# A change to a kernel

A Trainium2 kernel in raw Bass. Each change is traced through the code before it is run; then its result is given, and at the end why.

## The inputs

From the reference program:

~~~python
kernel_name = 'mk_xattn_ffn_d2_seqx_r8_6b820c'
~~~

The reference program's inputs, by name, type and shape:

~~~text
x: float32 [8, 128, 128]
ctx_1024: float32 [8, 128, 128]
mask_BxS2_bk0: bool [8, 128]
L0_xattn_ln_x_w: float32 [128]
L0_xattn_ln_x_b: float32 [128]
L0_xattn_ln_l_w: float32 [128]
L0_xattn_ln_l_b: float32 [128]
L0_xattn_Wq: float32 [128, 512]
L0_xattn_Wkv: float32 [128, 1024]
L0_xattn_q_scale: float32 [64]
L0_xattn_k_scale: float32 [64]
L0_xattn_Wo: float32 [512, 128]
L0_xattn_ln_o_w: float32 [128]
L0_xattn_ln_o_b: float32 [128]
L0_ffn_qweights: int32 [6, 128, 128]
L0_ffn_scales: float32 [6, 128, 8]
L0_ffn_biases: float32 [6, 128]
L0_ffn_lora_a: float32 [6, 32, 128]
L0_ffn_lora_b: float32 [6, 128, 32]
L0_ffn_ln_gamma: float32 [3, 128]
L0_ffn_ln_beta: float32 [3, 128]
L1_xattn_W_qa: float32 [8, 128, 128]
L1_xattn_b_qa: float32 [8, 128]
L1_xattn_W_ka: float32 [8, 128, 128]
L1_xattn_b_ka: float32 [8, 128]
L1_xattn_W_va: float32 [8, 128, 128]
L1_xattn_b_va: float32 [8, 128]
L1_xattn_W_qt: float32 [8, 128, 128]
L1_xattn_b_qt: float32 [8, 128]
L1_xattn_W_kt: float32 [8, 128, 128]
L1_xattn_b_kt: float32 [8, 128]
L1_xattn_W_vt: float32 [8, 128, 128]
L1_xattn_b_vt: float32 [8, 128]
L1_xattn_W_o: float32 [8, 128, 128]
L1_xattn_b_o: float32 [8, 128]
L1_xattn_W_ffn: float32 [8, 128, 128]
L1_xattn_b_ffn: float32 [8, 128]
L1_xattn_gamma: float32 [8, 128]
L1_xattn_beta: float32 [8, 128]
L1_xattn_gating_factor: float32 [8]
L1_ffn_w_gate: float32 [352, 128]
L1_ffn_w_up: float32 [352, 128]
L1_ffn_w_down: float32 [128, 352]
~~~

## The kernel

This version passes the check below. Parts that the changes do not touch are left out, as marked.

~~~python
import math
from contextlib import ExitStack
import numpy as np
import concourse.bass as bass
from concourse import mybir
from concourse.alu_op_type import AluOpType as ALU
F32, F32R, BF16 = mybir.dt.float32, mybir.dt.float32r, mybir.dt.bfloat16
ACT = mybir.ActivationFunctionType
AX = mybir.AxisListType
P = 128
B = 8
D = 128
H = 8
DH0 = 64
DH1 = D // H
# ... lines 16 to 40 left out
def build(nc, x, ctx, mask, wq, wkv, wo, qweights, qscales, lora_a, lora_b, vecs, ropebias, w1, gating,
          w_gate, w_up, w_down, consts, out):
    es = ExitStack()
    with es:
# ... lines 45 to 56 left out
        ident = cst[:, C_ID:C_ID + P]
# ... lines 58 to 62 left out
        x_rows = sb("x_rows", [P, B, D])
        c_rows = sb("c_rows", [P, B, D])
        wq_s = sb("wq_s", [P, H * DH0])
        wkv_s = sb("wkv_s", [P, 2 * H * DH0])
        wo_s = sb("wo_s", [P, PAIRS, D])
# ... lines 68 to 73 left out
        bc = sb("bc", [P, 10, P])
        BC_B1, BC_LNOW, BC_LNOB, BC_BVA, BC_BO, BC_BFFN = 0, 3, 4, 5, 7, 8
# ... lines 76 to 85 left out
        cn = sb("cn", [P, 2, D])
        xl = sb("xl", [P, 2, D])
# ... lines 88 to 109 left out
        y_rows = sb("y_rows", [P, B, D])
        qw_i = qkn[0][:, :, :].rearrange("p a b -> p (a b)")[:, 0:NLIN * D].bitcast(mybir.dt.int32)\
            .rearrange("p (l d) -> p l d", l=NLIN)
        qw_s = sb("qw_s", [P, NLIN, D // GROUP])
# ... lines 114 to 116 left out
        lbT = sb("lbT", [RANK, NLIN, D])
        wffn = sb("wffn", [P, NLIN, D])
        w1_s = qkn[1][:, :, :].rearrange("p a b -> p (a b)")[:, 0:8 * D].rearrange("p (m d) -> p m d", m=8)
        w1T = sb("w1T", [P, 8, D])
        w1rot = sb("w1rot", [P, 4, D])
        gate = sb("gate", [P, 1])
        NWG = 6 * D + FF
# ... lines 124 to 126 left out
        wdT = sb("wdT", [P, 3, D])
# ... lines 128 to 130 left out
        hT = big1[:, 0:1024]
# ... lines 132 to 137 left out
        rows_n = big1[:, 6144:7168].rearrange("p (b d) -> p b d", b=B)
# ... lines 139 to 160 left out
        R = [pb(f"ring{i}", 512) for i in range(2)]
        S = [pb(f"scores{c}", 1024) for c in range(2)]
        O = [pb(f"outs{i}", 512) for i in range(2)]
        banks = [R[0][:, :], R[1][:, :], S[0][:, 0:512], S[0][:, 512:1024], S[1][:, 0:512],
                 S[1][:, 512:1024], O[0][:, :], O[1][:, :]]
        ld = {n: sem(f"ld_{n}") for n in ("cst", "ctx", "x", "vec", "bc", "mask", "wkv", "wq", "wo", "ffn",
                                          "lora", "w1", "fp4")}
        stored = sem("stored")
        vchain = sem("vchain")
# ... lines 170 to 224 left out
        rows_ready = sem("rows_ready")
# ... lines 226 to 233 left out
        hrows_ps = sem("hrows_ps")
        x2_ready = sem("x2_ready")
# ... lines 236 to 240 left out
        rope_sum = sem("rope_sum")
# ... lines 242 to 267 left out
        def _(sp):
# ... lines 269 to 274 left out
            sp.dma_start(x_rows[:, :, :], x_src).then_inc(ld["x"], 16)
# ... lines 276 to 289 left out
            for t in range(B):
                sp.wait_ge(out_rdy, t + 1)
                sp.dma_start(out[t, :, :], x_rows[:, t, :]).then_inc(stored, 16)
            sp.wait_ge(stored, 16 * B)
        @block.gpsimd
        def _(pool):
# ... lines 296 to 312 left out
            def scale_qk(t, par):
                pool.wait_ge(A.xposed, count(t - 2, 2, 3))
                nc.gpsimd.tensor_tensor(
                    qkn[par][:, :, :].rearrange("p k (h d) -> p (k h) d", d=DH0),
                    raw[:, t, :, :].rearrange("p k (h d) -> p (k h) d", d=DH0),
                    rn[:, t, :].unsqueeze(2).broadcast_to([P, 3 * H, DH0]), ALU.mult).then_inc(A.input_ready, 1)
# ... lines 319 to 326 left out
            pool.wait_ge(ld["bc"], 64)
            nc.gpsimd.tensor_tensor(x_rows[:, :, :], x_rows[:, :, :],
                                    bc[:, BC_LNOB, :].unsqueeze(1).broadcast_to([P, B, P]), ALU.add)\
# ... lines 330 to 348 left out
            nc.gpsimd.memset(w4[FF - 2 * P:P, 0:6 * D].rearrange("p (k c i) -> p k c i", k=2, c=3)[:, :, 2, :], 0.0)\
# ... lines 350 to 372 left out
            def stage_q(t, par, k):
                pool.wait_ge(C.shifted, count(t - 2, 1, 2))
                kind = 2 * k + 1
                nc.gpsimd.tensor_tensor(
                    qblk[par][kind].rearrange("p (h n) -> p h n", h=H),
                    q_hl[:, kind, bass.ds(t * P, P)].unsqueeze(1).broadcast_to([P, H, P]),
                    headmask.unsqueeze(2).broadcast_to([P, H, P]), ALU.mult).then_inc(q_lower, 1)
# ... lines 380 to 393 left out
            pool.wait_ge(rows_ready, 2)
            nc.gpsimd.tensor_tensor(x3b, rows_n, bc[:, BC_BO, :].unsqueeze(1).broadcast_to([P, B, P]), ALU.add)\
# ... lines 396 to 420 left out
        def _(act):
# ... lines 422 to 426 left out
            for k, (row, n) in enumerate(((R_BIAS, 1), (R_BIAS + 2, 1), (R_BIAS + 4, 1), (R_LNOW, 6))):
                act.dma_start(bc[:, k:k + n, :], vecs[row:row + n, :].partition_broadcast(P)).then_inc(ld["bc"], 16)
# ... lines 429 to 436 left out
            def save_v(t, half):
                act.wait_ge(projected, count(t, (1, 4)[half], 5))
                nc.scalar.activation(
                    v0[:, t, half, 0:H * V0].rearrange("p (h n) -> p h n", n=V0)[:, :, 0:DH0],
                    banks[(3, 6)[half]].rearrange("p (h d) -> p h d", d=DH0), ACT.Copy).then_inc(v_saved, 1)
# ... lines 442 to 458 left out
            nc.scalar.activation(w1T[:, QA:KT, :], banks[2][:, 0:3 * D], ACT.Copy)
            nc.scalar.activation(w1T[:, KT, :], banks[2][:, 3 * D:4 * D], ACT.Copy, scale=gate[:, :])
            nc.scalar.activation(w1T[:, VA:WF + 1, :], banks[3], ACT.Copy).then_inc(prep_a, 1)
            act.wait_ge(prep_ps, 3)
            nc.scalar.activation(lbT[:, 0:4, :], banks[6][0:RANK, :], ACT.Copy)
            nc.scalar.activation(lbT[:, 4:6, :], banks[7][0:RANK, 0:2 * D], ACT.Copy).then_inc(prep_a, 1)
# ... lines 465 to 472 left out
            def hi_k(t, par, half):
                act.wait_ge(A.xposed, count(t, 1 + half, 3))
                act.wait_ge(A.shifted, count(t - 2, 1, 2))
                nc.scalar.activation(kT_hi[par][:, :, half * P:(half + 1) * P],
                                     R[1 - half][:, :].rearrange("p (k n) -> p k n", n=P), ACT.Copy,
                                     scale=kscol[:, :]).then_inc(A.hi_ready, 1)
            def hi_q(t, par):
                act.wait_ge(A.xposed, count(t, 0, 3))
                for e in range(2):
                    rows = slice(64 * e, 64 * e + 64)
                    last = nc.scalar.activation(qz_hi[par][rows, :, e, :],
                                                R[0][rows, :].rearrange("p (k n) -> p k n", n=P), ACT.Copy)
# ... lines 485 to 489 left out
            def outT(a, t, cols):
                act.wait_ge(a.oT_ps, count(t))
                act.wait_ge(a.y_ps, count(t - 1))
                nc.scalar.activation(oT[:, 0:cols // P, :], R[1][:, 0:cols], ACT.Copy).then_inc(a.oT_ready, 1)
            def save_y(t):
                act.wait_ge(A.y_ps, count(t))
                nc.scalar.activation(y_rows[:, t, :], R[1][:, 0:D], ACT.Copy).then_inc(A.y_ready, 1)
# ... lines 497 to 509 left out
            nc.scalar.activation(wffn[:, 0:4, :], banks[4], ACT.Copy)
            nc.scalar.activation(wffn[:, 4:6, :], banks[5][:, 0:2 * D], ACT.Copy).then_inc(prep_a, 1)
# ... lines 512 to 514 left out
            attend0(0, 0, False, True)
            with act.Fori(0, B // 2 - 1) as i:
                attend0(2 * i + 1, 1, True, True)
                attend0(2 * i + 2, 0, True, True)
            attend0(B - 1, 1, True, False)
            outT(A, B - 1, 512)
            save_y(B - 1)
            def hidden_transposed(g):
                for t in (2 * g, 2 * g + 1):
                    act.wait_ge(hqT_ps, t + 1)
                    if t >= 2:
                        act.wait_ge(dn_ps, t - 1)
                    nc.scalar.activation(hqT[t % 2][:, 0:2 * P], R[t % 2][:, 0:2 * P], ACT.Copy)
                    nc.scalar.activation(hqT[t % 2][0:CW[2], 2 * P:3 * P], R[t % 2][0:CW[2], 2 * P:3 * P],
                                         ACT.Copy).then_inc(hqT_rdy, 1)
            def rows_transposed(n, dst, scale=1.0, bias=0.0):
                act.wait_ge(rowsT_ps, n)
                for g in range(2):
                    last = nc.scalar.activation(dst[:, g * 512:(g + 1) * 512], R[g][:, :], ACT.Identity, bias=bias,
                                                scale=scale)
                last.then_inc(rowsT, 1)
            def upper(n):
                w, g = ROTATIONS[n]
                act.wait_ge(rope_sum, n + 1)
                src = rope_t[n // 4][2 * (n % 2)]
                if w in (KA, KT):
                    m = (KA, KT).index(w)
                    dst = k_hl[:, 4 * g:4 * g + 4, 2 * m, :]
                    nc.scalar.activation(dst.bitcast(F32R), src.rearrange("p (b n) -> p b n", n=P), ACT.Copy)
                    nc.scalar.activation(k_bf[:, m, g * 512:(g + 1) * 512], src, ACT.Copy).then_inc(rope_hi, 1)
                else:
                    nc.scalar.activation(q_hl[:, 2 * (QA, QT).index(w), g * 512:(g + 1) * 512].bitcast(F32R), src,
                                         ACT.Copy).then_inc(rope_hi, 1)
            act.wait_ge(ctxT_ps, 1)
            for g in range(2):
                last = nc.scalar.activation(ctxT[:, g * 512:(g + 1) * 512], banks[2 + g], ACT.Copy)
            last.then_inc(ctxT_rdy, 1)
            rows_transposed(1, hT)
            for blk in range(3):
                for g in range(2):
                    n = 2 * blk + g + 1
                    act.wait_ge(upT_ps, n)
                    nc.scalar.activation(gT[g], banks[4 + g], ACT.Gelu, bias=vcol[:, R_BETA + blk:R_BETA + blk + 1],
                                         scale=vcol[:, R_GAMMA + blk:R_GAMMA + blk + 1]).then_inc(gelu, 1)
                for g in range(2):
                    act.wait_ge(down_ps, 2 * blk + g + 1)
                    nc.scalar.activation(hT[:, g * 512:(g + 1) * 512], banks[6 + g], ACT.Identity,
                                         bias=vcol[:, R_BIAS + 2 * blk + 1:R_BIAS + 2 * blk + 2]).then_inc(h_ready, 1)
                upper(blk)
# ... lines 564 to 569 stand in the diff
            for k in range(2):
                for c, width in enumerate(CW):
                    nc.scalar.activation(wguT[:, k, c * P:c * P + width], banks[2 + k][:, c * P:c * P + width], ACT.Copy)
            for c, width in enumerate(CW):
                last = nc.scalar.activation(wdT[0:width, c, :], R[0][0:width, c * P:(c + 1) * P], ACT.Copy)
            last.then_inc(w4T_rdy, 1)
            def narrow_q(t, par, k):
                act.wait_ge(C.scored, count(t - 2, 3, 4))
                act.wait_ge(q_spread, count(t, k, 2))
                nc.scalar.activation(q_bf[par][:, k, :, :].rearrange("p h n -> p (h n)"),
                                     qblk[par][2 * k].bitcast(F32), ACT.Copy).then_inc(q_narrow, 1)
            def transposed_z(t, par):
                act.wait_ge(C.oT_ps, count(t + 1))
                act.wait_ge(zff_ps, count(t - 2))
                nc.scalar.activation(zT[par], R[1][:, P:2 * P], ACT.Identity, bias=vcol[:, R_B1:R_B1 + 1],
                                     scale=vcol[:, R_G1:R_G1 + 1]).then_inc(zT_ready, 1)
            def attend1(t, par, behind, more):
                if more >= 1:
                    narrow_q(t + 1, 1 - par, 1)
                exponentials(C, t, 0, 0.0)
                if behind >= 2:
                    transposed_z(t - 2, par)
                if behind >= 1:
                    outT(C, t - 1, P)
                exponentials(C, t, 1, 0.0)
                if more >= 2:
                    narrow_q(t + 2, par, 0)
            narrow_q(0, 0, 0)
            narrow_q(0, 0, 1)
            upper(6)
            narrow_q(1, 1, 0)
            upper(7)
            attend1(0, 0, 0, 2)
            attend1(1, 1, 1, 2)
            with act.Fori(1, B // 2 - 1) as i:
                attend1(2 * i, 0, 2, 2)
                attend1(2 * i + 1, 1, 2, 2)
            attend1(B - 2, 0, 2, 1)
            attend1(B - 1, 1, 2, 0)
            def rows_quantized(g):
                act.wait_ge(xqT_ps, g + 1)
                nc.scalar.activation(xqT[g], R[g][:, :], ACT.Copy).then_inc(xqT_rdy, 1)
            def silus(t):
                act.wait_ge(gu_ps, t + 1)
                nc.scalar.activation(sil[t % 2], banks[2 + 2 * (t % 2)][:, 0:FF], ACT.Silu).then_inc(silu, 1)
            rows_quantized(0)
            transposed_z(B - 2, 0)
# ... lines 617 to 634 left out
        def _(dve):
# ... lines 636 to 642 left out
            nc.vector.tensor_copy(ident_bf[:, :], ident)
# ... lines 644 to 646 left out
            nc.vector.tensor_scalar(mask_f[:, :], mask_u8[:, :], MASKED, -MASKED, ALU.mult, ALU.add)
            dve.wait_ge(zeroed, 1)
            nc.vector.tensor_scalar(maskrow[0:1, :, 0:P], maskr_u8[:, :].rearrange("o (b t) -> o b t", b=B),
                                    MASKED, -MASKED, ALU.mult, ALU.add)
# ... lines 651 to 669 left out
            nc.vector.tensor_scalar(vpe[:, 0:B], mv[:, 0:B, 1], EPS, None, ALU.add).then_inc(statd, 1)
            dve.wait_ge(prep_a, 1)
            link(nc.vector.tensor_scalar(gate[:, :], gate[:, :], 1.0, None, ALU.add))
            nc.vector.reciprocal(gate[:, :], gate[:, :]).then_inc(prep_v, 1)
            dve.wait_ge(ld["x"], 16)
            for t in range(B, 2 * B):
                last = nc.vector.bn_stats(stat[:, t, :], x_rows[:, t - B, :])
# ... lines 677 to 680 left out
            nc.vector.tensor_scalar(vpe[:, B:2 * B], mv[:, B:2 * B, 1], 1.0 + EPS, EPS * EPS, ALU.mult, ALU.add)\
                .then_inc(statd, 1)
            dve.wait_ge(ld["ffn"], 32)
            link(nc.vector.tensor_scalar(w_deq, qw_i, 1.0 / 7.5, -1.0, ALU.mult, ALU.add))
            nc.vector.tensor_tensor(w_deq.rearrange("p l (g c) -> p (l g) c", c=GROUP),
                                    w_deq.rearrange("p l (g c) -> p (l g) c", c=GROUP),
                                    qw_s[:, :, :].rearrange("p l g -> p (l g)").unsqueeze(2)
                                    .broadcast_to([P, NLIN * D // GROUP, GROUP]), ALU.mult).then_inc(prep_v, 1)
# ... lines 689 to 696 left out
            def normalize(t, par):
# ... lines 698 to 700 left out
                nc.vector.tensor_scalar(xl[:, par, :], x_rows[:, t, :], mv[:, t + B, 0:1], rstd[:, bass.ds(t + B, 1)],
                                        ALU.subtract, ALU.mult).then_inc(ln_ready, 1)
            def save_qk(t, k):
                dve.wait_ge(squared, count(t, k, 3))
                nc.vector.tensor_copy(raw[:, t, k, :], banks[(2, 4, 5)[k]]).then_inc(copied, 1)
                nc.vector.tensor_reduce(ssq[:, t, k * H:(k + 1) * H],
                                        sq[:, k * 512:(k + 1) * 512].rearrange("p (h d) -> p h d", d=DH0),
                                        axis=AX.X, op=ALU.add).then_inc(summed, 1)
# ... lines 709 to 743 left out
            def max_operand(a, t, par):
                dve.wait_ge(a.maxT, count(t))
                dve.wait_ge(a.shifted, count(t - 2, 1, 2))
                nc.vector.tensor_tensor(mblk[par][0:H, :, :],
                                        R[1][0:H, 0:P].unsqueeze(1).broadcast_to([H, 4, P]),
                                        cst[0:H, C_M4:C_M4 + 4].unsqueeze(2).broadcast_to([H, 4, P]),
                                        ALU.mult).then_inc(a.mblk_ready, 1)
            def divide(a, t, g, dh):
# ... lines 752 to 756 left out
                nc.vector.tensor_tensor(
                    o_rows[:, 4 * g * dh:4 * (g + 1) * dh].rearrange("p (h d) -> p h d", d=dh), heads[:, :, 0:dh],
                    rden[:, 4 * g:4 * g + 4].unsqueeze(2).broadcast_to([P, 4, dh]), ALU.mult).then_inc(a.divided, 1)
            def moments(src, at, tiles, eps_scale=1.0):
                for t in range(tiles):
                    last = nc.vector.bn_stats(stat[:, at + t, :], src[:, t, :])
                link(last)
                for t in range(tiles):
                    last = nc.vector.bn_aggr(mv[:, at + t, :], stat[:, at + t, :])
                link(last)
                nc.vector.tensor_scalar(vpe[:, at:at + tiles], mv[:, at:at + tiles, 1], EPS, None, ALU.add)\
                    .then_inc(statd, 1)
            def normalized(n, dst, src, at, tiles):
                dve.wait_ge(powed, n)
                for t in range(tiles):
                    last = nc.vector.tensor_scalar(dst[:, t, :], src[:, t, :], mv[:, at + t, 0:1],
                                                   rstd[:, at + t:at + t + 1], ALU.subtract, ALU.mult)
                return last
            def along(v, tiles=B):
                return v.unsqueeze(1).broadcast_to([P, tiles, P])
            def quantize_levels(src, n, between=None):
# ... lines 778 to 780 left out
                spread = lambda v: v[:, 0:blocks].unsqueeze(2).broadcast_to([P, blocks, GROUP])
# ... lines 782 to 791 left out
                link(nc.vector.tensor_tensor(sum_, ratio, step, ALU.add))
# ... lines 793 to 796 left out
            def levels_scaled(dst, levels, n):
                as_blocks = lambda v: v.rearrange("p (b c) -> p b c", c=GROUP)
                return nc.vector.tensor_tensor(
                    as_blocks(dst), as_blocks(levels),
                    sc4[:, 0:n // GROUP].unsqueeze(2).broadcast_to([P, n // GROUP, GROUP]), ALU.mult)
# ... lines 802 to 807 left out
            def y_variance(t, par):
                dve.wait_ge(y_moments, count(t, 1, 3))
                nc.vector.tensor_scalar(vpe[:, bass.ds(t, 1)], mv[:, par, 1:2], EPS, None, ALU.add).then_inc(y_moments, 1)
            def residual(t, par):
                nc.vector.scalar_tensor_tensor(out=y_rows[:, t, :], in0=y_rows[:, t, :], scalar=mv[:, par, 0:1],
                                               in1=bc[:, BC_LNOW, :], op0=ALU.subtract, op1=ALU.mult)\
# ... lines 814 to 816 left out
                nc.vector.scalar_tensor_tensor(out=x_rows[:, t, :], in0=y_rows[:, t, :],
                                               scalar=rstd[:, bass.ds(t, 1)], in1=x_rows[:, t, :], op0=ALU.mult,
                                               op1=ALU.add).then_inc(x_moments, 1)
            def x_sums(t, par):
                nc.vector.bn_stats(stat[:, 2 + par, :], x_rows[:, t, :]).then_inc(x_moments, 1)
            def x_mean(t, par):
                nc.vector.bn_aggr(mv[:, 2 + par, :], stat[:, 2 + par, :]).then_inc(x_moments, 1)
            def x_variance(t, par):
                dve.wait_ge(x_moments, count(t, 3, 5))
                nc.vector.tensor_scalar(vpe[:, bass.ds(t + B, 1)], mv[:, 2 + par, 1:2], EPS, None, ALU.add)\
                    .then_inc(x_moments, 1)
            def x_rows_normed(t, par):
                dve.wait_ge(x_powed, count(t))
                nc.vector.tensor_scalar(y_rows[:, t, :], x_rows[:, t, :], mv[:, 2 + par, 0:1], rstd[:, bass.ds(t + B, 1)],
# ... lines 831 to 869 left out
            dve.wait_ge(ld["bc"], 64)
# ... lines 871 to 905 left out
            for k in range(4):
                dve.wait_ge(v1_ps, k + 1)
                last = nc.vector.tensor_tensor(
                    v1[:, 2 * k:2 * k + 2, :, 0:H * V1].rearrange("p b c (h n) -> p (b c) h n", n=V1)[:, :, :, 0:DH1],
                    banks[4 + k].rearrange("p (c h d) -> p c h d", c=4, d=DH1),
                    bc[:, BC_BVA:BC_BVA + 2, :].rearrange("p c (h d) -> p c h d", d=DH1).unsqueeze(1)
                    .broadcast_to([P, 2, 2, H, DH1]), ALU.add)
                last.then_inc(v1_rdy, 1)
            as4 = lambda v: v.rearrange("p (b n) -> p b n", n=P)
            def rotation(n):
                w, g = ROTATIONS[n]
                cos, sin = (2, 3) if w in (KA, KT) else (0, 1)
                t0, t1 = rope_t[n // 4][2 * (n % 2)], rope_t[n // 4][2 * (n % 2) + 1]
                straight, turned = rope_banks(n)
                dve.wait_ge(rope_ps, n + 1)
                if n >= 2:
                    dve.wait_ge(rope_rdy, n - 1)
                nc.vector.scalar_tensor_tensor(out=as4(t0), in0=as4(banks[straight]),
                                               scalar=vcol[:, R_BQA + w:R_BQA + w + 1],
                                               in1=along(rope[:, cos, :], 4), op0=ALU.add, op1=ALU.mult)
                link(nc.vector.scalar_tensor_tensor(out=as4(t1), in0=as4(banks[turned]), scalar=rbcol[:, w:w + 1],
                                                    in1=along(rope[:, sin, :], 4), op0=ALU.add, op1=ALU.mult))
                nc.vector.tensor_tensor(t0, t0, t1, ALU.add).then_inc(rope_sum, 1)
            def rotation_parts(n):
                w, g = ROTATIONS[n]
                m = (KA, KT, QA, QT).index(w)
                t0 = rope_t[n // 4][2 * (n % 2)]
                dve.wait_ge(rope_hi, n + 1)
                if m < 2:
                    hi, lo = k_hl[:, 4 * g:4 * g + 4, 2 * m, :], k_hl[:, 4 * g:4 * g + 4, 2 * m + 1, :]
                    nc.vector.tensor_tensor(lo.bitcast(F32R), as4(t0), hi, ALU.subtract).then_inc(rope_rdy, 1)
                else:
                    hi = q_hl[:, 2 * (m - 2), g * 512:(g + 1) * 512]
                    lo = q_hl[:, 2 * (m - 2) + 1, g * 512:(g + 1) * 512]
                    nc.vector.tensor_tensor(lo.bitcast(F32R), t0, hi, ALU.subtract).then_inc(rope_rdy, 1)
            for blk in range(3):
                for g in range(2):
                    n = 2 * blk + g + 1
                    dve.wait_ge(up_ps, n)
                    moments(banks[2 + g].rearrange("p (t d) -> p t d", d=D), 4 * g, 4)
                for g in range(2):
                    n = 2 * blk + g + 1
                    rows = banks[2 + g].rearrange("p (t d) -> p t d", d=D)
                    if n > 2:
                        dve.wait_ge(upT_ps, n - 2)
                    normalized(2 + n, yn[g].rearrange("p (t d) -> p t d", d=D), rows, 4 * g, 4).then_inc(up_norm, 1)
                if blk:
                    rotation_parts(blk - 1)
# ... lines 954 to 967 stand in the diff
            rotation(4)
            rotation(5)
            rotation_parts(4)
            rotation_parts(5)
            def spread_q(t, par, k):
                dve.wait_ge(C.shifted, count(t - 2, k, 2))
                nc.vector.tensor_tensor(
                    qblk[par][2 * k].rearrange("p (h n) -> p h n", h=H),
                    q_hl[:, 2 * k, bass.ds(t * P, P)].unsqueeze(1).broadcast_to([P, H, P]),
                    headmask.unsqueeze(2).broadcast_to([P, H, P]), ALU.mult).then_inc(q_spread, 1)
            def save_z(t):
                dve.wait_ge(C.y_ps, count(t))
                nc.vector.tensor_tensor(z_rows[:, t, :], R[1][:, 0:D], x3b[:, t, :], ALU.add).then_inc(C.y_ready, 1)
            def z_sums(t, par):
                nc.vector.bn_stats(stat[:, par, :], z_rows[:, t, :]).then_inc(z_moments, 1)
            def z_mean(t, par):
                nc.vector.bn_aggr(mv[:, par, :], stat[:, par, :]).then_inc(z_moments, 1)
            def z_variance(t, par):
                dve.wait_ge(z_moments, count(t, 1, 3))
                nc.vector.tensor_scalar(vpe[:, bass.ds(t, 1)], mv[:, par, 1:2], EPS, None, ALU.add).then_inc(z_moments, 1)
            def z_normalized(t, par):
                dve.wait_ge(z_powed, count(t))
                dve.wait_ge(C.oT_ps, count(t - 1))
                nc.vector.tensor_scalar(zn[par], z_rows[:, t, :], mv[:, par, 0:1], rstd[:, bass.ds(t, 1)],
                                        ALU.subtract, ALU.mult).then_inc(z_normed, 1)
            def x4_biased(t):
                dve.wait_ge(zff_ps, count(t))
                nc.vector.tensor_tensor(z_rows[:, t, :], R[1][:, D:2 * D], bc[:, BC_BFFN, :], ALU.add)\
                    .then_inc(x4_moments, 1)
            def x4_added(t):
                dve.wait_ge(x4_moments, count(t, 0, 5))
                nc.vector.scalar_tensor_tensor(out=x_rows[:, t, :], in0=z_rows[:, t, :], scalar=0.0,
                                               in1=x_rows[:, t, :], op0=ALU.max, op1=ALU.add).then_inc(x4_moments, 1)
            def x4_sums(t, par):
                nc.vector.bn_stats(stat[:, 2 + par, :], x_rows[:, t, :]).then_inc(x4_moments, 1)
            def x4_mean(t, par):
                nc.vector.bn_aggr(mv[:, 2 + par, :], stat[:, 2 + par, :]).then_inc(x4_moments, 1)
            def x4_variance(t, par):
                dve.wait_ge(x4_moments, count(t, 3, 5))
                nc.vector.tensor_copy(means[:, bass.ds(t, 1)], mv[:, 2 + par, 0:1])
                nc.vector.tensor_scalar(vpe[:, bass.ds(t + B, 1)], mv[:, 2 + par, 1:2], EPS, None, ALU.add)\
                    .then_inc(x4_moments, 1)
            def attend1_vecs(t, par, behind, more):
                if more >= 2:
                    spread_q(t + 2, par, 0)
                maximum(C, t + 1, 1 - par, 0)
                if behind >= 1:
                    save_z(t - 1)
                if behind >= 2:
                    x4_biased(t - 2)
                if behind >= 1:
                    dve.wait_ge(C.y_ready, count(t - 1))
                maximum(C, t + 1, 1 - par, 1)
                if behind >= 1:
                    z_sums(t - 1, 1 - par)
                if behind >= 2:
                    x4_added(t - 2)
                    dve.wait_ge(x4_moments, count(t - 2, 1, 5))
                if behind >= 1:
                    dve.wait_ge(z_moments, count(t - 1, 0, 3))
                maximum(C, t + 1, 1 - par, 2)
                if behind >= 1:
                    z_mean(t - 1, 1 - par)
                if behind >= 2:
                    x4_sums(t - 2, par)
                    dve.wait_ge(x4_moments, count(t - 2, 2, 5))
                maximum(C, t + 1, 1 - par, 3)
                if behind >= 1:
                    z_variance(t - 1, 1 - par)
                if behind >= 2:
                    x4_mean(t - 2, par)
                divide(C, t, 0, DH1)
                max_operand(C, t + 1, 1 - par)
                if behind >= 2:
                    x4_variance(t - 2, par)
                if more >= 2:
                    spread_q(t + 2, par, 1)
                divide(C, t, 1, DH1)
                if behind >= 1:
                    z_normalized(t - 1, 1 - par)
            dve.wait_ge(rope_rdy, 6)
            spread_q(0, 0, 0)
            spread_q(0, 0, 1)
            rotation(6)
            rotation_parts(6)
            maximum(C, 0, 0, 0)
            maximum(C, 0, 0, 1)
            maximum(C, 0, 0, 2)
            maximum(C, 0, 0, 3)
            max_operand(C, 0, 0)
            spread_q(1, 1, 0)
            spread_q(1, 1, 1)
            rotation(7)
# ... lines 1061 to 1066 stand in the diff
                attend1_vecs(2 * i + 1, 1, 2, 2)
            def x4_normalized(g):
                for t in range(4 * g, 4 * g + 4):
                    dve.wait_ge(x4_powed, count(t))
                    last = nc.vector.tensor_scalar(rows_n[:, t, :], x_rows[:, t, :], means[:, t:t + 1],
                                                   rstd[:, B + t:B + t + 1], ALU.subtract, ALU.mult)
                link(last)
            x4_normalized(0)
            attend1_vecs(B - 2, 0, 2, 1)
            def quantize_rows(g, between=None):
                at = slice(g * 512, (g + 1) * 512)
                levels = quantize_levels(rows_n.rearrange("p b d -> p (b d)")[:, at], 512, between)
                dve.wait_ge(vchain, done[0])
                levels_scaled(xq[:, at], levels, 512).then_inc(xq_rdy, 1)
            def z_rest(t, par):
                dve.wait_ge(C.y_ready, count(t))
                z_sums(t, par)
                dve.wait_ge(z_moments, count(t, 0, 3))
                z_mean(t, par)
                z_variance(t, par)
            def x4_rest(t, par):
                x4_biased(t)
                x4_added(t)
                dve.wait_ge(x4_moments, count(t, 1, 5))
                x4_sums(t, par)
                dve.wait_ge(x4_moments, count(t, 2, 5))
                x4_mean(t, par)
                x4_variance(t, par)
            def gated(t):
                dve.wait_ge(silu, t + 1)
                at = (t % 2) * FF
                nc.vector.tensor_tensor(hidden[(t // 2) % 2][:, at:at + FF], sil[t % 2],
                                        banks[3 + 2 * (t % 2)][:, 0:FF], ALU.mult).then_inc(hid, 1)
            def quantize_hidden(g, between=None):
                dve.wait_ge(hid, 2 * g + 2)
                if g >= 2:
                    dve.wait_ge(hqT_ps, 2 * g - 2)
                levels = quantize_levels(hidden[g % 2], 2 * FF, between)
                dve.wait_ge(vchain, done[0])
                levels_scaled(hq[g % 2], levels, 2 * FF).then_inc(hq_rdy, 1)
            def add_ffn(g):
                for t in (2 * g, 2 * g + 1):
                    dve.wait_ge(dn_ps, t + 1)
                    nc.vector.tensor_tensor(x_rows[:, t, :], banks[6 + t % 2][:, 0:D], x_rows[:, t, :], ALU.add)\
                        .then_inc(out_rdy, 1)
            def rows_of_next_to_last():
                save_z(B - 2)
# ... lines 1114 to 1138 left out
        def _(pe):
            mm = nc.tensor.matmul
            pe.wait_ge(vchain, 1)
            pe.wait_ge(ld["vec"], 32)
            nc.tensor.transpose(R[0][:, 0:NVEC], vec_rows[:, :], ident[0:NVEC, 0:NVEC])
            nc.tensor.transpose(R[0][:, 32:36], rb_rot[:, :], ident[0:4, 0:4])
            nc.tensor.transpose(R[0][:, 40:40 + B], mask_f[:, :], ident[0:B, 0:B]).then_inc(prep_ps, 1)
            pe.wait_ge(ld["w1"], 32)
            for m in range(8):
                last = nc.tensor.transpose(banks[2 + m // 4][:, (m % 4) * P:(m % 4 + 1) * P], w1_s[:, m, :], ident)
            last.then_inc(prep_ps, 1)
            pe.wait_ge(ld["lora"], 48)
            for l in range(NLIN):
                last = nc.tensor.transpose(banks[6 + l // 4][0:RANK, (l % 4) * P:(l % 4 + 1) * P], lb_rows[:, l, :],
                                           ident)
            last.then_inc(prep_ps, 1)
            def transposes(t, par):
                pe.wait_ge(ln_ready, count(t))
                pe.wait_ge(lnT_ready, count(t - 2, 1, 2))
                nc.tensor.transpose(R[par][:, 0:P], cn[:, par, :], ident)
                nc.tensor.transpose(R[par][:, P:2 * P], xl[:, par, :], ident).then_inc(xposed, 1)
            def project(t, par, more):
# ... lines 1161 to 1163 left out
                mm(banks[2], cT[par][:, :], wkv_s[:, 0:512], start=True, stop=True).then_inc(projected, 1)
                pe.wait_ge(v_saved, count(t - 1, 0, 2))
                mm(banks[3], cT[par][:, :], wkv_s[:, 512:1024], start=True, stop=True).then_inc(projected, 1)
# ... lines 1167 to 1171 left out
                mm(banks[4], lT[par][:, :], wq_s[:, :], start=True, stop=True).then_inc(projected, 1)
                pe.wait_ge(copied, count(t - 1, 2, 3))
                pe.wait_ge(squared, count(t - 1, 2, 3))
                mm(banks[5], lT[par][:, :], wkv_s[:, 0:512], start=True, stop=True).then_inc(projected, 1)
                pe.wait_ge(v_saved, count(t - 1, 1, 2))
                mm(banks[6], lT[par][:, :], wkv_s[:, 512:1024], start=True, stop=True).then_inc(projected, 1)
# ... lines 1178 to 1190 left out
            for l in range(NLIN):
                dst = banks[4 + l // 4][:, (l % 4) * P:(l % 4 + 1) * P]
                mm(dst, w_deq[:, l, :], ident, start=True, stop=False)
                last = mm(dst, la_s[l // 4][:, l % 4, :], lbT[:, l, :], start=False, stop=True)
            last.then_inc(prep_ps, 1)
            def qk_transposes(t, par, which):
# ... lines 1197 to 1204 left out
                for pair in range(PAIRS):
                    last = nc.tensor.transpose(R[which % 2][:, pair * P:(pair + 1) * P],
                                               qkn[par][:, (1, 0, 2)[which], pair * P:(pair + 1) * P], ident)
# ... lines 1208 to 1213 left out
            def scores_for_max(t, par, pair):
# ... lines 1215 to 1218 left out
                mm(R[bank][:, :], row0hot[:, :], maskrow[:, t, :].unsqueeze(1).broadcast_to([P, 2, 2 * P]),
                   start=True, stop=False)
                for e in range(2):
                    last = mm(R[bank][:, e * 256:(e + 1) * 256], qz_hi[par][:, pair, e, :], kT_hi[par][:, pair, :],
                              start=False, stop=(e == 1))
                last.then_inc(A.scored, 1)
            def max_transpose(a, t, par):
                pe.wait_ge(a.maxed, count(t, 3, 4))
                mm(R[1][0:H, 0:P], negmax[par][:, :], ident_bf[:, :], start=True, stop=True).then_inc(a.maxT, 1)
            def shifted_scores0(t, par, half, g):
# ... lines 1229 to 1232 left out
                mm(bank, grouphot[:, g, :], mblk[par][:, :, :], start=True, stop=False)
                for pair in (2 * g, 2 * g + 1):
                    dst = S[half][:, pair * 256:(pair + 1) * 256]
                    keys = slice(half * P, (half + 1) * P)
                    mm(dst, kT_hi[par][:, pair, keys], qz_hi[par][:, pair, :, :], start=False, stop=False)
                    mm(dst, kT_hi[par][:, pair, keys], qz_lo[par][:, pair, :, :], start=False, stop=False)
                    last = mm(dst, kT_lo[par][:, pair, keys], qz_hi[par][:, pair, :, :], start=False,
# ... lines 1240 to 1242 left out
            def mix(a, t, pair, v, width):
# ... lines 1244 to 1247 left out
                for h in (2 * pair, 2 * pair + 1):
                    for half in range(2):
                        last = mm(O[pair // 2][:, (h % 4) * VN:(h % 4 + 1) * VN], probs[half][:, h, :],
                                  v[:, t, half, h * width:h * width + VN], start=(half == 0), stop=(half == 1))
                last.then_inc(a.mixed, 1)
            def out_transposes(a, t, tiles):
                pe.wait_ge(a.divided, count(t, 1, 2))
                for k in range(tiles):
                    last = nc.tensor.transpose(R[1][:, k * P:(k + 1) * P], o_rows[:, k * P:(k + 1) * P], ident)
                last.then_inc(a.oT_ps, 1)
            def project_out0(t):
                pe.wait_ge(A.oT_ready, count(t))
                for pair in range(PAIRS):
                    last = mm(R[1][:, 0:D], oT[:, pair, :], wo_s[:, pair, :], start=(pair == 0),
# ... lines 1262 to 1269 left out
                    qk_transposes(t + 1, 1 - par, 1)
                shifted_scores0(t, par, 1, 0)
                if more:
                    qk_transposes(t + 1, 1 - par, 2)
                shifted_scores0(t, par, 1, 1)
                if before:
                    if more:
                        pe.wait_ge(A.lo_ready, count(t + 1, 1, 3))
                    out_transposes(A, t - 1, PAIRS)
                if more:
                    scores_for_max(t + 1, 1 - par, 0)
                if before:
                    project_out0(t - 1)
                if more:
                    scores_for_max(t + 1, 1 - par, 1)
                mix(A, t, 0, v0, V0)
                if more:
                    scores_for_max(t + 1, 1 - par, 2)
                mix(A, t, 1, v0, V0)
                if more:
                    scores_for_max(t + 1, 1 - par, 3)
                mix(A, t, 2, v0, V0)
                if more:
                    max_transpose(A, t + 1, 1 - par)
                mix(A, t, 3, v0, V0)
            for which in range(3):
                qk_transposes(0, 0, which)
            for pair in range(4):
                scores_for_max(0, 0, pair)
            max_transpose(A, 0, 0)
            attend0_mms(0, 0, False, True)
            pe.wait_ge(ld["wo"], 16)
            with pe.Fori(0, B // 2 - 1) as i:
                attend0_mms(2 * i + 1, 1, True, True)
                attend0_mms(2 * i + 2, 0, True, True)
            attend0_mms(B - 1, 1, True, False)
            pe.wait_ge(A.y_ready, count(B - 2))
            out_transposes(A, B - 1, PAIRS)
            project_out0(B - 1)
            pe.wait_ge(A.expd, count(B - 1, 1, 2))
            for t in range(B):
                last = nc.tensor.transpose(banks[2 + t // 4][:, (t % 4) * P:(t % 4 + 1) * P], c_rows[:, t, :], ident)
            last.then_inc(ctxT_ps, 1)
            pe.wait_ge(ctxT_rdy, 1)
            pe.wait_ge(A.divided, count(B - 1, 1, 2))
            for t in range(B):
                last = mm(banks[4 + t // 2][:, (t % 2) * 256:(t % 2 + 1) * 256], ctxT[:, t * P:(t + 1) * P],
# ... lines 1317 to 1322 stand in the diff
                last = nc.tensor.transpose(R[t // 4][:, (t % 4) * P:(t % 4 + 1) * P], y_rows[:, t, :], ident)
            last.then_inc(rowsT_ps, 1)
            pe.wait_ge(rowsT, 1)
            def rotation_products(n):
                w, g = ROTATIONS[n]
                src = (ctxT if w in (KA, KT) else x3T)[:, g * 512:(g + 1) * 512]
                if n in (1, 2):
                    pe.wait_ge(rope_sum, n)
                elif n >= 5:
                    pe.wait_ge(rope_sum, n - 1)
# ... lines 1333 to 1344 stand in the diff
                    if n > 2:
                        pe.wait_ge(h_ready, n - 2)
                    for t in range(4):
                        last = mm(banks[2 + g][:, t * P:(t + 1) * P], hT[:, (4 * g + t) * P:(4 * g + t + 1) * P],
                                  wffn[:, 2 * blk, :], start=False, stop=t == 3)
                    last.then_inc(up_ps, 1)
                rotation_products(blk)
                for g in range(2):
                    if blk == 0:
                        pe.wait_ge(v1_rdy, g + 3)
                    mm(banks[6 + g], ident, hT[:, g * 512:(g + 1) * 512], start=True, stop=False)
                for g in range(2):
                    n = 2 * blk + g + 1
                    pe.wait_ge(up_norm, n)
                    if n > 2:
                        pe.wait_ge(gelu, n - 2)
                    else:
                        pe.wait_ge(v1_rdy, n)
                    for t in range(4):
                        last = nc.tensor.transpose(banks[4 + g][:, t * P:(t + 1) * P], yn[g][:, t * P:(t + 1) * P],
                                                   ident)
# ... lines 1366 to 1382 stand in the diff
                    last = nc.tensor.transpose(R[g][:, (t % 4) * P:(t % 4 + 1) * P], rows_n[:, t, :], ident)
                last.then_inc(rowsT_ps, 1)
            for g in range(2):
                pe.wait_ge(rowsT, 2 + g)
# ... lines 1387 to 1392 stand in the diff
                                        w4q[0:width, (3 * k + c) * D:(3 * k + c + 1) * D], ident[0:width, 0:width])
            for c, width in enumerate(CW):
                last = nc.tensor.transpose(R[0][0:width, c * P:(c + 1) * P],
                                           w4q[:, 768 + c * P:768 + c * P + width], ident)
            last.then_inc(w4T_ps, 1)
            def scores_for_max1(t, par, pair):
                bank = PAIR_BANK[pair]
                if pair == 0:
                    pe.wait_ge(q_narrow, count(t, 1, 2))
                bank_free(C, t, pair)
                for e in range(2):
                    for k in range(2):
                        last = mm(R[bank][:, e * 256 + k * P:e * 256 + (k + 1) * P],
                                  q_bf[par][:, k, 2 * pair + e, :], k_bf[:, k, bass.ds(t * P, P)], start=True,
                                  stop=True)
                last.then_inc(C.scored, 1)
            def shifted_scores1(t, par, half):
                pe.wait_ge(C.mblk_ready, count(t))
                pe.wait_ge(k_staged, count(t))
                pe.wait_ge(q_lower, count(t, 1, 2))
                pe.wait_ge(C.expd, count(t - 1, half, 2))
                for g in range(2):
                    bank = S[half][:, g * 512:(g + 1) * 512]
                    cols = slice(g * 512, (g + 1) * 512)
                    k_hi, k_lo = k_st[par][:, 2 * half, :], k_st[par][:, 2 * half + 1, :]
                    q_hi, q_lo = qblk[par][2 * half][:, cols], qblk[par][2 * half + 1][:, cols]
                    mm(bank, grouphot[:, g, :], mblk[par][:, :, :], start=True, stop=False)
                    mm(bank, k_hi, q_hi, start=False, stop=False)
                    mm(bank, k_hi, q_lo, start=False, stop=False)
                    last = mm(bank, k_lo, q_hi, start=False, stop=True)
                last.then_inc(C.shifted, 1)
            def z_and_out_transposes(t, par):
                pe.wait_ge(z_normed, count(t))
                pe.wait_ge(C.mblk_ready, count(t + 2))
                nc.tensor.transpose(R[1][:, P:2 * P], zn[par], ident)
                out_transposes(C, t + 1, 1)
            def last_linear(t, par):
                pe.wait_ge(zT_ready, count(t))
                mm(R[1][:, D:2 * D], zT[par], w1T[:, WF, :], start=True, stop=True).then_inc(zff_ps, 1)
            def project_out1(t):
                pe.wait_ge(C.oT_ready, count(t))
                mm(R[1][:, 0:D], oT[:, 0, :], w1T[:, WO, :], start=True, stop=True).then_inc(C.y_ps, 1)
            def attend1_mms(t, par, behind, more):
                shifted_scores1(t, par, 0)
                if behind >= 2:
                    z_and_out_transposes(t - 2, par)
# ... lines 1439 to 1474 left out
            def gate_up(t):
                if t >= 2:
                    pe.wait_ge(hid, t - 1)
                for k in range(2):
                    last = mm(banks[2 + 2 * (t % 2) + k][:, 0:FF], xqT[t // 4][:, (t % 4) * P:(t % 4 + 1) * P],
                              wguT[:, k, :], start=True, stop=True)
                last.then_inc(gu_ps, 1)
            def down(g):
                pe.wait_ge(hq_rdy, g + 1)
                for t in (2 * g, 2 * g + 1):
# ... lines 1485 to 1487 left out
                    for c, width in enumerate(CW):
                        last = nc.tensor.transpose(R[t % 2][0:width, c * P:(c + 1) * P],
                                                   hq[g % 2][:, at + c * P:at + c * P + width], ident)
                    last.then_inc(hqT_ps, 1)
                for t in (2 * g, 2 * g + 1):
# ... lines 1493 to 1495 left out
                    for c, width in enumerate(CW):
                        last = mm(banks[6 + t % 2][:, 0:D], hqT[t % 2][0:width, c * P:(c + 1) * P],
                                  wdT[0:width, c, :], start=(c == 0), stop=(c == 2))
                    last.then_inc(dn_ps, 1)
            def quantized_to_T(g):
                pe.wait_ge(xq_rdy, g + 1)
                for t in range(4):
                    last = nc.tensor.transpose(R[g][:, t * P:(t + 1) * P], xq[:, (4 * g + t) * P:(4 * g + t + 1) * P],
                                               ident)
# ... lines 1505 to 1509 left out
            nc.tensor.transpose(R[1][:, P:2 * P], zn[0], ident)
# ... lines 1511 to 1519 left out
            nc.tensor.transpose(R[1][:, P:2 * P], zn[1], ident).then_inc(zT_ps, 1)
# ... lines 1521 to 1550 left out
def kernel(**i):
# ... lines 1552 to 1578 left out
    out = nc.dram_tensor("out_rows", (B, P, D), F32, kind="ExternalOutput").ap()
# ... lines 1580 to 1582 left out
~~~

## The check

Each version is built for the chip and then run in the instruction-level simulator with its race detector on. The run must end, and the outputs must be finite and agree with the reference within bounds. A version can fail by a data race, a semaphore race, a deadlock, NaN or inf, wrong values, a read of memory that it has not written, or a refusal by the build. The simulator fills memory that was never written with NaN and refuses most reads of bytes that still belong to an earlier tile.

## Change 1, to the kernel above

~~~diff
--- before.py
+++ after.py
@@ -564,6 +564,10 @@
             for g in range(2):
                 act.wait_ge(rowsT_ps, 2 + g)
                 nc.scalar.activation(x3T[:, g * 512:(g + 1) * 512], R[g][:, :], ACT.Copy).then_inc(rowsT, 1)
+            for g in range(2):
+                act.wait_ge(rows_ready, g + 1)
+                nc.scalar.activation(x_rows[:, 4 * g:4 * g + 4, :].rearrange("p t d -> p (t d)"), banks[2 + g],
+                                     ACT.Copy).then_inc(x2_ready, 1)
             for n in range(3, 6):
                 upper(n)
             act.wait_ge(w4T_ps, 1)
@@ -954,14 +958,11 @@
                 rotation(blk)
             for g in range(2):
                 dve.wait_ge(hrows_ps, g + 1)
-                part = x_rows[:, 4 * g:4 * g + 4, :]
-                nc.vector.tensor_tensor(part, R[g][:, :].rearrange("p (t d) -> p t d", d=D), part, ALU.add)\
-                    .then_inc(x2_ready, 1)
-                dve.wait_ge(x2_ready, g + 1)
-                moments(part, 4 * g, 4)
+                moments(banks[2 + g].rearrange("p (t d) -> p t d", d=D), 4 * g, 4)
             rotation_parts(2)
             for g in range(2):
-                normalized(9 + g, rows_n[:, 4 * g:4 * g + 4, :], x_rows[:, 4 * g:4 * g + 4, :], 4 * g, 4)\
+                normalized(9 + g, rows_n[:, 4 * g:4 * g + 4, :],
+                           banks[2 + g].rearrange("p (t d) -> p t d", d=D), 4 * g, 4)\
                     .then_inc(rows_ready, 1)
             rotation(3)
             rotation_parts(3)
@@ -1061,6 +1062,7 @@
             rotation_parts(7)
             attend1_vecs(0, 0, 0, 2)
             dve.wait_ge(x3b_ready, 1)
+            dve.wait_ge(x2_ready, 2)
             attend1_vecs(1, 1, 1, 2)
             with dve.Fori(1, B // 2 - 1) as i:
                 attend1_vecs(2 * i, 0, 2, 2)
@@ -1317,6 +1319,11 @@
                           w1T[:, VA:VT + 1, :], start=True, stop=True)
                 if t % 2:
                     last.then_inc(v1_ps, 1)
+            def up_bias(blk, g):
+                mm(banks[2 + g].rearrange("p (t d) -> p t d", d=D), ident,
+                   bc[:, BC_B1 + blk, :].unsqueeze(1).broadcast_to([P, 4, P]), start=True, stop=False)
+            up_bias(0, 0)
+            up_bias(0, 1)
             pe.wait_ge(A.y_ready, count(B - 1))
             for t in range(B):
                 pe.wait_ge(x_normed, count(t))
@@ -1333,12 +1340,7 @@
                 straight, turned = rope_banks(n)
                 mm(banks[straight], w1T[:, w, :], src, start=True, stop=True)
                 mm(banks[turned], w1rot[:, w, :], src, start=True, stop=True).then_inc(rope_ps, 1)
-            def up_bias(blk, g):
-                mm(banks[2 + g].rearrange("p (t d) -> p t d", d=D), ident,
-                   bc[:, BC_B1 + blk, :].unsqueeze(1).broadcast_to([P, 4, P]), start=True, stop=False)
             pe.wait_ge(prep_v, 4)
-            up_bias(0, 0)
-            up_bias(0, 1)
             for blk in range(3):
                 for g in range(2):
                     n = 2 * blk + g + 1
@@ -1366,17 +1368,21 @@
                     last.then_inc(upT_ps, 1)
                     if blk < 2:
                         up_bias(blk + 1, g)
+                    else:
+                        mm(banks[2 + g], ident, x_rows[:, 4 * g:4 * g + 4, :].rearrange("p t d -> p (t d)"),
+                           start=True, stop=False)
                 for g in range(2):
                     n = 2 * blk + g + 1
                     pe.wait_ge(gelu, n)
                     mm(banks[6 + g], wffn[:, 2 * blk + 1, :], gT[g], start=False, stop=True).then_inc(down_ps, 1)
-            pe.wait_ge(rope_sum, 3)
             for g in range(2):
                 pe.wait_ge(h_ready, 5 + g)
                 for t in range(4 * g, 4 * g + 4):
-                    last = nc.tensor.transpose(R[g][:, (t % 4) * P:(t % 4 + 1) * P], hT[:, t * P:(t + 1) * P], ident)
+                    last = mm(banks[2 + g][:, (t % 4) * P:(t % 4 + 1) * P], hT[:, t * P:(t + 1) * P], ident,
+                              start=False, stop=t % 4 == 3)
                 last.then_inc(hrows_ps, 1)
             rotation_products(3)
+            pe.wait_ge(rope_sum, 3)
             for g in range(2):
                 pe.wait_ge(rows_ready, g + 1)
                 for t in range(4 * g, 4 * g + 4):
@@ -1387,6 +1393,7 @@
                 rotation_products(4 + 2 * g)
                 rotation_products(5 + 2 * g)
             pe.wait_ge(w4q_rdy, 1)
+            pe.wait_ge(x2_ready, 2)
             for k in range(2):
                 for c, width in enumerate(CW):
                     nc.tensor.transpose(banks[2 + k][:, c * P:c * P + width],
~~~

### Trace

**Step 1. The diff, hunk by hunk.**
- ACT: two new copies, `banks[2 + g]` to `x_rows[:, 4g:4g+4, :]`. Each waits `rows_ready >= g+1` and increments `x2_ready`.
- DVE: the add of `R[g]` into `x_rows`, its `x2_ready` increment and its wait go. `moments` and `normalized(9+g)` now read `banks[2+g]`.
- DVE: new `x2_ready >= 2` before `attend1_vecs(1, ...)`.
- PE: `up_bias` and its two blk-0 calls move ahead of `A.y_ready`, so ahead of `prep_v >= 4`.
- PE: at blk 2, an identity matmul puts `x_rows` in `banks[2+g]` with start=True. The h transposes to `R[g]` become accumulating matmuls into `banks[2+g]`. `rope_sum >= 3` moves after `rotation_products(3)`.
- PE: new `x2_ready >= 2` before the w4 transposes into `banks[2+k]`.

**Step 2. Early `up_bias(0, g)`: are banks 2 and 3 free?** They last held the ctx transposes, read by ACT in two copies, the second with `last.then_inc(ctxT_rdy, 1)`. PE runs `pe.wait_ge(ctxT_rdy, 1)` before the v1 products, so both reads are over, ScalarE being strict FIFO. Earlier score reads are covered by `pe.wait_ge(A.expd, count(B - 1, 1, 2))`. The v1 products use banks 4 to 7, and the row transposes use R. Nothing printed touches banks 2 or 3 until the blk-0 up products with start=False. The bias therefore survives.

**Step 3. Early `up_bias`: has `bc` landed for PE?** It reads `bc[:, BC_B1 + 0, :]`, filled by ACT-queue DMAs counted in `ld["bc"]` to 64. No printed PE wait names that semaphore. PE does pass `A.divided >= count(B-1, 1, 2)` before v1, and DVE increments that in `divide`. DVE holds `dve.wait_ge(ld["bc"], 64)`, and `residual(t, par)` reads `bc[:, BC_LNOW, :]`, indexing `rstd` by `bass.ds(t, 1)`, the form of a rolling loop over attention tiles. The placement of the calls in 871-905 is left out. A residual for an early tile must follow the bc wait, and belongs to the pipeline that precedes the last tile's divide. The printed facts point to an ordered load; no printed line contradicts it. The `prep_v >= 4` wait still stands before the products that read `wffn`.

**Step 4. x into the bank at blk 2.** For g=0, PE has passed `up_norm >= 5`. DVE increments that on `normalized(7, ...)` of bank 2, after both moments. For g=1 it is `up_norm >= 6`. The start=True write to bank 2 may overlap DVE's read of bank 3, which is a separate bank. `x_rows` itself: PE waited `x_normed >= count(t)` for each of 8 tiles, and each increment comes from an instruction that reads `x_rows` after `residual` wrote it. No printed writer follows before ACT's new copies. Operands are `ident` [128,128] and [128,512] from SBUF, F32, one bank wide: legal.

**Step 5. Does the sum equal the old one?** `mm(out, hT_slice, ident)` computes hT_slice.T @ I, that is rows of h, 128 by 128. Before it, x fills all 512 columns with start=True, which clears the bits of that bank and sets them. The Trainium skill's PSUM page states that a matmul without `first_mm` adds where the bit is set. Four column quarters t%4 = 0..3 each get one addition. For g=0 the tiles are 0..3, for g=1 4..7. Between these matmuls the down products write banks 6 and 7, not 2 or 3. So x + h arises in the bank. `h_ready >= 5+g` covers ACT's last write of that hT half.

**Step 6. DVE reads.** `hrows_ps >= 1` precedes moments on bank 2 while PE may write bank 3, and `hrows_ps >= 2` precedes bank 3. `moments` still increments `statd` once per g, so the powers at `powed` 9 and 10 keep their counts. `bn_stats` and `tensor_scalar` take one PSUM tensor; the blk loop uses the same shapes. The removed `x2_ready` wait guarded only the removed SBUF write.

**Step 7. The moved `rope_sum >= 3`.** It guarded R, used by rotation 2. The h matmuls leave R alone. The next writers of R are the `rows_n` transposes, after the wait. Might `rotation_products(3)` need it? `rope_banks` is left out. n=3 cannot use R: the row transposes fill R right after it, with no wait for `rope_sum` 4. Could it use banks 2 and 3, now occupied? For n=5 the wait is `rope_sum` 4, for n=7 it is 6, which fits an odd set sharing banks. Products 7 are followed by w4 transposes into banks 2 and 3 with no wait for rotation 7, so a pair 2/3 there would already have been overwritten in the passing version. That leaves 4 to 7, freed by `gelu` 6 and `h_ready` 6.

**Step 8. ACT copies.** g=0: ACT has passed `rowsT_ps >= 3`, which PE gives after `rows_ready >= 2`, so both DVE normalizations are complete before either copy. DVE and ACT therefore never meet on banks 2 or 3. PE's read of `x_rows` preceded `hrows_ps`, then DVE, then `rows_ready`: the overwrite is ordered. DVE's next work is rotation 3, on other banks. The output slice is 512 contiguous fp32.

**Step 9. Consumers of `x_rows` and of the banks.** PE waits `x2_ready >= 2` before overwriting banks 2 and 3. DVE's first use of x2 is `x4_added(0)` at t=2 in the loop; its wait comes before tile 1. Printed Pool code takes `rows_n`, not `x_rows`, into `x3b`. Pool lines 396-420 are left out.

**Step 10. Can the waits cycle?** ACT's copies need `rows_ready` 2. DVE gets there through `rotation_parts(2)`, needing `rope_hi` 3 from `upper(2)`, earlier on ACT. `rotation_parts(3)` needs `upper(3)`, after the copies; the copies do not need it. PE at rotations 5, 6 and 7 needs `rope_sum` 4, 5, 6, all reachable from DVE with ACT past its copies. PE's `x2_ready` follows already released work. `rope_sum` 3 comes from `rotation(2)`, which DVE issues before its `hrows_ps` waits. `x2_ready` has only ACT as printed producer, reaching 2. No cycle.

**Step 11. Weighing.** No printed line yields a fault. The riskiest new access is the early read of `bc`, whose order rests on DVE's bc wait preceding the last `divide`, and on PE's `A.divided` wait. Next is ACT's read of banks 2 and 3, closed by `pe.wait_ge(x2_ready, 2)`. The forecast is a pass, with a data race as the likeliest alternative.

Verdict before the run: it passes the check (chance of passing: 85 in 100).

### Result

The version passed the check.

## Why change 1 passed

A near version failed with a data race:

~~~text
PsumBankConflict: PSUM bank conflict (core 0): Activation READ(scores0) and the earlier DVE READ(scores0) both use PSUM bank 2, partitions 0-31, and nothing orders them: the earlier instruction is DVE instruction #399 and engine Activation is only synchronized with DVE instructions through #395.
Prior Instruction I-2004 : DVE BNStats out=[dt.float32@stat_set+18:[[96, 128], [1, 6]]] in=[dt.float32@scores0_set+384:[[1024, 128], [1, 128]]]  update:S[vchain]++1
Current Instruction I-852 : ACT Activation wait:S[hrows_ps]>=1 out=[dt.float32@x_rows_set:[[1024, 128], [1, 512]]] in=[dt.float32@scores0_set:[[1024, 128], [1, 512]], 0, 1, 0] func=ActivationFunctionType.Copy  update:S[x2_ready]++1
~~~

From that version to this one:

~~~diff
--- before.py
+++ after.py
@@ -563,10 +563,10 @@
                 upper(blk)
             for g in range(2):
-                act.wait_ge(hrows_ps, g + 1)
+                act.wait_ge(rowsT_ps, 2 + g)
+                nc.scalar.activation(x3T[:, g * 512:(g + 1) * 512], R[g][:, :], ACT.Copy).then_inc(rowsT, 1)
+            for g in range(2):
+                act.wait_ge(rows_ready, g + 1)
                 nc.scalar.activation(x_rows[:, 4 * g:4 * g + 4, :].rearrange("p t d -> p (t d)"), banks[2 + g],
                                      ACT.Copy).then_inc(x2_ready, 1)
-            for g in range(2):
-                act.wait_ge(rowsT_ps, 2 + g)
-                nc.scalar.activation(x3T[:, g * 512:(g + 1) * 512], R[g][:, :], ACT.Copy).then_inc(rowsT, 1)
             for n in range(3, 6):
                 upper(n)
~~~

The easiest place to break is the new ScalarE read of banks 2 and 3. In this version VectorE reads those same banks for the statistics and for the normalization, so two engines read one bank. ScalarE's copy waits `act.wait_ge(rows_ready, g + 1)`, and VectorE raises `rows_ready` on the last `normalized(9 + g, ...)` instruction for that bank, after its `moments`. ScalarE therefore starts on a bank only when VectorE has finished with it.

The near version waited `act.wait_ge(hrows_ps, g + 1)` there instead. That is the semaphore VectorE itself waits on before `moments`, so both engines were released together. The message names the pair: VectorE BNStats I-2004 and the ScalarE Copy I-852, both reading `scores0` in bank 2, with I-852 waiting `S[hrows_ps]>=1`.

The rule comes from the message and from the Trainium skill's PSUM page: two engines may not be in one bank and quadrant at once, reads against reads included. The page reports ScalarE-read with VectorE-read raising the collision error on trn2.

The copies also moved behind the `x3T` copies. TensorE raises `rowsT_ps` to 3 only after `rows_ready` 2, and no printed wait before that needs `x2_ready`, so the new order forms no cycle.

Afterwards `pe.wait_ge(x2_ready, 2)` keeps TensorE's w4 transposes off both banks.

The trace in hindsight. Step 8 decided it: `rows_ready` orders VectorE's reads before ScalarE's. Its stronger claim also holds: ScalarE has passed `rowsT_ps >= 3` first, so both normalizations are over before either copy. Step 11 ranked the early `bc` read riskiest and the ScalarE read second; the near run failed at the second.

Step 11 is wrong to call the ScalarE read closed by `pe.wait_ge(x2_ready, 2)`: that wait only holds back TensorE's later writes, and the near version, whose printed differences are all on ScalarE, kept it and still failed against VectorE. Step 3 rested on left-out lines for the placement of `residual`; step 7 inferred the banks of `rope_banks`; step 9 left Pool lines unseen. The pass settles these three doubts in the simulator's terms: no race on `bc`, on the rotation banks or on `x_rows` was reported.

To carry over. When a change lets a second engine read a PSUM bank, check that its wait covers the other engine's last read of that bank, and is not just the producer's semaphore that releases both readers.
